# A change to a kernel

A Trainium2 kernel in raw Bass. Each change is traced through the code before it is run; then its result is given, and at the end why.

## The inputs

The reference program's inputs, by name, type and shape:

~~~text
x: float32 [8, 1024, 1024]
ctx_512: float32 [8, 64, 256]
L0_xattn_Wq: float32 [1024, 1024]
L0_xattn_Wkv_expand: float32 [2048, 256]
L0_xattn_Wout: float32 [1024, 1024]
L0_ffn_weight: bfloat16 [1024, 1024]
~~~

## The kernel

This version passes the check below. Parts that the changes do not touch are left out, as marked.

~~~python
from contextlib import ExitStack
import concourse.bass as bass
from concourse import mybir
F32 = mybir.dt.float32
F16 = mybir.dt.float16
BF16 = mybir.dt.bfloat16
U32 = mybir.dt.uint32
ALU = mybir.AluOpType
ACT = mybir.ActivationFunctionType
AX = mybir.AxisListType
ROWS_MAX = bass.bass_isa.ReduceOp.max
P = 128
# ... lines 13 to 16 left out
M_SCALE = 2.0 ** -20
N_SCALE = 2.0 ** -14
# ... lines 19 to 23 left out
ROUND_UNDER = 2.0 ** 20 - 4.0
ROUND_UNDER = 2.0 ** 20 - 4.0
ROUND_LEAST = 1.5 * 2.0 ** 14
# ... lines 27 to 29 left out
def xattn_ffn_kernel(nc, x, ctx, Wq, Wkv, Wout, Wffn, out):
    B, S, H = x.shape
    SK, L = ctx.shape[1:]
    NH = H // HD
    NP = NH // 2
    CT = H // P
    LT = L // P
    TB = S // P
    T = B * TB
    KEYS = B * SK
    HALF = 512
    REST = SK - 1
    RH = NH // 2 * REST
# ... lines 43 to 45 left out
    with ExitStack() as scope:
        def sb(name, shape, dt):
            return scope.enter_context(nc.sbuf_tensor(name, shape, dt))
        def sem(name):
            return scope.enter_context(nc.semaphore(name))
        x1_dram = nc.dram_tensor("x1_scratch", [T * P, H], F32, kind="Internal").ap()
        kv_dram = nc.dram_tensor("kv_scratch", [2, P, 2 * NP, KEYS], F16, kind="Internal").ap()
        wq_stack = sb("wq_stack", [P, NH, H], F16)
# ... lines 54 to 58 left out
        w8_raw = sb("w8_raw", [P, CT, H], BF16)
# ... lines 60 to 75 left out
        xt_blocks = [blocks(i) for i in (5, 8)]
        pt_blocks = [blocks(i) for i in (10, 11)]
        ident = sb("ident", [P, P], F32)
        ident_bf = sb("ident_bf", [P, P], BF16)
        ident_half = sb("ident_half", [P, P], F16)
# ... lines 81 to 86 stand in the diff
        from_f16 = sb("from_f16", [P, 4], F32)
        score_scale = sb("score_scale", [P, 1], F32)
        out_scale = sb("out_scale", [P, 1], F32)
        small = sb("small", [P, 16], F32)
        stats_a = sb("stats_a", [P, 2, 6], F32)
        stats_b = sb("stats_b", [P, 3, 6], F32)
        mv_a = [sb(f"mv_a{i}", [P, 2], F32) for i in (0, 1)]
        mv_b = sb("mv_b", [P, 2], F32)
        veps = [sb(f"veps_x{i}", [P, 1], F32) for i in (0, 1)]
        rstd = [sb(f"rstd_x{i}", [P, 1], F32) for i in (0, 1)]
        neg_mean = [sb(f"neg_mean{i}", [P, 1], F32) for i in (0, 1)]
        wait_carrier = sb("wait_carrier", [P, 1], F32)
        w_amax = sb("w_amax", [P, CT], F32)
# ... lines 100 to 102 left out
        mean1 = sb("mean1", [P, T], F32)
        var1 = sb("var1", [P, T], F32)
        rstd1 = sb("rstd1", [P, T], F32)
        peak1 = sb("peak1", [P, T], F32)
        quant_ab = sb("quant_ab", [P, 2 * T], F32)
        quant_a, quant_b = quant_ab[:, 0:T], quant_ab[:, T:2 * T]
        w_spread = quant_ab[:, 0:P]
        spread = tile_space[:, 9, 0:P]
        quant_a20, quant_b20 = ident[:, 0:T], ident[:, T:2 * T]
        ps_all = scope.enter_context(nc.psum_tensor("ps_all", [P, 4 * H], F32))
        ps_s, ps_o, ps_x, ps_p = (ps_all[:, i * H:(i + 1) * H] for i in range(4))
# ... lines 114 to 128 left out
        PEAK_PS = [ps_p[:, 0:2 * P], ps_s[:, 0:P], ps_o[:, 0:P], ps_p[:, 0:P]]
# ... lines 130 to 152 left out
        dve_step = sem("dve_step")
# ... lines 154 to 170 left out
        grow_full = [sem("grow_full0"), sem("grow_full1")]
# ... lines 172 to 187 left out
        kept = sem("kept")
# ... lines 189 to 193 left out
        rstd1_ready = sem("rstd1_ready")
# ... lines 195 to 201 left out
        w_magnitude = sem("w_magnitude")
        x_amax_rows = sem("x_amax_rows")
        x_amax_turned = sem("x_amax_turned")
        o_part = sem("o_part")
        last_p_turned = sem("last_p_turned")
# ... lines 207 to 215 stand in the diff
        v_ready = sem("v_ready")
        v_first = sem("v_first")
        y_half = sem("y_half")
        y_part = sem("y_part")
        end_sum = sem("end_sum")
        r_ready = sem("r_ready")
        r_full = sem("r_full")
        rt_ready = sem("rt_ready")
        rows_turned = [sem(f"rows_turned{k}") for k in range(4)]
        evens_turned = [sem(f"evens_turned{k}") for k in range(4)]
        y_full = sem("y_full")
        y_ready = sem("y_ready")
# ... lines 228 to 239 stand in the diff
        flat_n = flat(n_buf)
        v_t, a_t = ([flat_n[:, i * 2048:(i + 1) * 2048].bitcast(F32) for i in (k, k + 1)] for k in (0, 2))
        r_t = [tile_space[:, 10, :].bitcast(BF16)[:, i * H:(i + 1) * H] for i in (0, 1)]
        rt_t = [tile_space[:, 11, :].bitcast(BF16)[:, i * H:(i + 1) * H] for i in (0, 1)]
        y_t = [tile_space[:, 12, :].bitcast(BF16)[:, i * H:(i + 1) * H] for i in (0, 1)]
        rows_buf, turned_buf = (wq_stack[:].rearrange("p h c -> p (h c)")[:, i:i + 4 * H].bitcast(BF16)
                                .rearrange("p (k c) -> p k c", k=4) for i in (0, 4 * H))
        KEPT = T - TB
        kept_x1 = [wq_stack[:].rearrange("p h c -> p (h c)")[:, i * 2 * H:(i + 1) * 2 * H].bitcast(F32) for i in range(4, 8)] + [
            wo_t[:, 1].rearrange("p j c -> p (j c)")[:, i * 2 * H:(i + 1) * 2 * H].bitcast(F32) for i in range(4)]
# ... lines 250 to 255 stand in the diff
            return kept_x1[t - KEPT] if isinstance(t, int) and t >= KEPT else x1[e]
# ... lines 257 to 263 stand in the diff
        ORDER0 = "soxsoxposxpos"
        SLOTS0 = [(ps_s, ps_o, ps_x, ps_p)["soxp".index(k)] for k in ORDER0]
        EARLIER0 = [max((m for m in range(n) if ORDER0[m] == ORDER0[n]), default=None) for n in range(13)]
        KV_USES = (3, 4, 5, 6, 9, 10, 11, 12)
        PEAKS_AT = 4
        WOUT_PS = [(ps_o, ps_p, ps_x)[i] for i in (0, 1, 2, 0, 1, 2, 1, 0)]
        WOUT_AT = {1: 4, 2: 5, 3: 6, 4: 7}
        FIRST_PAIR_AT, SECOND_PAIR_AT = 5, 8
        def is_step(tt, n):
            return isinstance(tt, int) and tt == n
        QUAD = CT // 2
        grow_ps = [ps_p, ps_x]
        AMAX_AT = {(1, 2): (0, 1), (1, 3): (2, 3), (1, 4): (4, 5), (1, 5): (6, 7)}
        QUANT_AT = {(3 + a // 2, 2 + a % 2 * 2): a for a in range(CT)}
        def uses(b, grown, c):
            return b * CT + grown * QUAD + c // 2
# ... lines 280 to 310 left out
        def _(sp):
# ... lines 312 to 363 left out
            def next_k(b):
                sp.wait_ge(grow_full[1], uses(b - 1, 0, CT - 1) + 1)
                load_k(lambda s: kv_dram[s, :, 0:NP, bass.ds(b * SK, SK)])
            def next_v(b):
                sp.wait_ge(grow_full[1], uses(b - 1, 1, CT - 1) + 1)
# ... lines 369 to 373 left out
            def step(b, tt, e, t):
                known = isinstance(t, int)
# ... lines 376 to 378 left out
                if is_step(tt, 3 if b == 0 else 0) and not (known and t >= T - TB):
                    next_k(b + 1)
                if is_step(tt, 5) and not (known and t >= T - TB):
                    next_v(b + 1)
                if not known or t + 2 < T:
                    sp.wait_ge(x_lo, t + 3)
                    if not known or t + 4 < T:
                        load_x(xa, got_xa, t + 4, e)
                    turn_x(t + 2, e)
                if not known or t + 1 < T:
                    sp.wait_ge(p_lo, t + 2)
# ... lines 390 to 395 stand in the diff
            for b in range(B):
                batch(sp, b, step, unroll=b in (0, B - 1))
            def load_x1(t, i):
                sp.dma_start(x2[i], x1_dram[bass.ds(t * P, P), :]).then_inc(got_x1[i], 16)
            def store_out(t, i):
                sp.wait_ge(sum_ready, t + 1)
                sp.dma_start(out_rows[bass.ds(t * P, P), :], x2_at(t, i)).then_inc(out_stored[i], 16)
            def reload(q, i):
                sp.wait_ge(out_stored[i], q * 16 + 16)
                load_x1((q + 1) * X2 + i, i)
# ... lines 406 to 410 left out
            sp.wait_ge(x1_done, KEPT)
            for t in (8, 9, 12, 13, 14, 15):
                load_x1(t, t)
            sp.wait_ge(x1_done, T)
            for t in (10, 11):
# ... lines 416 to 433 stand in the diff
                if t % 2 == 1 and 2 * BY_DMA <= t + 3 < T:
                    turn_evens((t + 3) // 2)
                store_out(t, t % X2)
                if X2 <= t + X2 - 1 < KEPT:
                    reload((t - 1) // X2, (t - 1) % X2)
            for k in range(2):
                cols = slice((1 - k) * HALF, (2 - k) * HALF)
                sp.wait_ge(end_sum, k + 1)
                sp.dma_start(out_rows[(T - 1) * P:T * P, cols], kept_x1[TB - 1][:, cols]).then_inc(out_stored[X2 - 1], 16)
            for i in range(X2):
                sp.wait_ge(out_stored[i], 16 * (T // X2) + (16 if i == X2 - 1 else 0))
# ... lines 445 to 447 left out
        def _(pool):
# ... lines 449 to 457 left out
            nc.gpsimd.tensor_copy(ident_bf[:], ident[:]).then_inc(const_made, 1)
# ... lines 459 to 462 left out
                nc.gpsimd.tensor_tensor(rstd[e][:], veps[e][:], minus_half[:, 0:1], ALU.pow).then_inc(rstd_ready, 1)
            with pool.Fori(0, T // 2) as j:
                inverse_deviation(2 * j, 0)
                inverse_deviation(2 * j + 1, 1)
            for k, part in enumerate((slice(0, T - TB), slice(T - TB, T - 1), slice(T - 1, T))):
# ... lines 468 to 473 stand in the diff
            with pool.Fori(0, T // X2 - 1) as q:
                for i in range(X2):
                    add_y(q * X2 + i, i)
            for i in range(X2 - 1):
                add_y(T - X2 + i, i)
        @block.tensor
        def _(pe):
            use = [0]
            def next_slot():
# ... lines 483 to 485 left out
                if before in KV_USES:
                    pe.wait_ge(kv_read, KV_USES.index(before) + 1)
                elif before is not None:
                    pe.wait_ge(turned_read, sum(k not in KV_USES for k in range(before + 1)))
# ... lines 490 to 492 left out
            to = next_slot()
            for lt in range(LT):
                for a in range(KEYS // P):
                    mm = nc.tensor.transpose(to[:, (lt * 4 + a) * P:(lt * 4 + a + 1) * P],
                                             ctx_f[:, a, lt * P:(lt + 1) * P], ident[:])
            mm.then_inc(turned, 1)
            def turn_wkv(q):
                pe.wait_ge(got_wkv[q], 16)
                to = next_slot()
                for lt in range(LT):
                    for a in range(4):
                        mm = nc.tensor.transpose(to[:, (lt * 4 + a) * P:(lt * 4 + a + 1) * P],
                                                 wkv_f[:, 4 * q + a, lt * P:(lt + 1) * P], ident[:])
                mm.then_inc(turned, 1)
            def expand(g2):
# ... lines 508 to 510 left out
                to = next_slot()
                for half in range(2):
                    g = 2 * g2 + half
                    for lt in range(LT):
                        mm = nc.tensor.matmul(to[:, half * HALF:(half + 1) * HALF],
# ... lines 516 to 518 left out
            def turn_peaks(i):
                pe.wait_ge(peak_rows, i + 1)
                for k in range(2 if i == 0 else 1):
                    mm = nc.tensor.transpose(PEAK_PS[i][:, k * P:(k + 1) * P], peak_spread[i][:, k * P:(k + 1) * P], ident[:])
# ... lines 523 to 544 left out
            def make_m(ct, n, keys=lambda s, j: k_rows[:, s, j, :]):
                to = grow_ps[ct % 2]
                if not is_step(n, 0):
                    pe.wait_ge(grow_free[ct % 2], n)
                for j in range(NP):
                    for i, (ws, ks) in enumerate(PASSES):
                        for k, rows in enumerate((EVEN, ODD)):
                            h = 2 * j + k
                            mm = nc.tensor.matmul(to[:, place(h) * SK:(place(h) + 1) * SK],
# ... lines 554 to 560 left out
            def turn_wout(j):
                pe.wait_ge(got_wout[3], 16)
                pe.wait_ge(*WOUT_FREE[j])
                for a in range(CT):
                    mm = nc.tensor.transpose(WOUT_PS[j][:, a * P:(a + 1) * P], wout_f[:, a, j * P:(j + 1) * P], ident[:])
                mm.then_inc(wout_full, 1)
            def make_n_pair(b, m):
# ... lines 568 to 571 left out
                for i, (vs, ws) in enumerate(PASSES):
                    for half in range(2):
                        cols = slice(half * HALF, (half + 1) * HALF)
                        for q, j in enumerate((2 * m, 2 * m + 1)):
                            keys = (EVEN, ODD)[q]
                            for k, rows in enumerate((EVEN, ODD)):
                                mm = nc.tensor.matmul(grow_ps[k][keys, cols], v_rows[rows, vs, j, :],
                                                      wo_t[rows, ws, j, cols],
                                                      start=(i == 0), stop=(i == len(PASSES) - 1))
                                if i == len(PASSES) - 1 and half == 1 and q == 1:
                                    mm.then_inc(grow_full[k], 1)
            def scores(left, weave=lambda c: None, ready=lambda c: None, mask=False):
                for c in range(CT):
# ... lines 585 to 590 left out
                    for i, (ls, rs) in enumerate(PASSES):
                        for half in range(2):
                            mm = nc.tensor.matmul(ps_s[:, half * HALF:half * HALF + RH],
# ... lines 594 to 597 left out
                    if c == CT - 1:
                        mm.then_inc(s_full, 1)
                    weave(c + 1)
            def split_product(to, left, right, full, weave=lambda c: None, ready=lambda c: None, block=lambda c: c):
                for c in range(CT):
                    ready(c)
                    j = block(c)
                    for i, (ls, rs) in enumerate(PASSES):
                        for half in range(2):
                            cols = slice(half * HALF, (half + 1) * HALF)
                            mm = nc.tensor.matmul(to[:, cols], left[:, ls, j * P:(j + 1) * P], right[:, rs, j, cols],
                                                  start=(c == 0 and i == 0),
                                                  stop=(c == CT - 1 and i == len(PASSES) - 1))
                    if c == CT - 1:
                        mm.then_inc(full, 1)
                    weave(c + 1)
            def turn(to, tile, full, by=ident):
# ... lines 615 to 625 stand in the diff
            def step(b, tt, e, t):
                known = isinstance(t, int)
                last = known and t >= T - TB
                n_here = is_step(tt, 0)
                if n_here:
                    pe.wait_ge(got_v, 32 * b + 128)
                if not known or t + 1 < T:
                    m_last = is_step(tt, TB - 1)
                    m_next = is_step(tt, TB - 2) and not last
                    pe.wait_ge(x_turned, 16 * t + 32)
                    pe.wait_ge(s_read, t + 1)
                    if m_next:
# ... lines 638 to 640 left out
                        if b >= 3:
                            pe.wait_ge(w8_ready, 2 * (b - 2))
# ... lines 643 to 655 left out
                    def m_chunk(c):
                        if m_last:
                            pe.wait_ge(grow_free[c % 2], uses(b + 1, 0, c) + 1)
# ... lines 659 to 673 left out
                elif known and t == T - 1:
                    for k, cols in enumerate(LAST_COLS):
                        if k == 2:
                            pe.wait_ge(x1_ready, t + 1)
                        for c in range(CT):
                            for i, (ls, rs) in enumerate(PASSES):
                                mm = nc.tensor.matmul(LAST_PS[k][:, cols], pt_buf[e][:, ls, c * P:(c + 1) * P],
# ... lines 681 to 688 left out
                else:
                    def n_chunk(c):
                        if n_here:
                            pe.wait_ge(grow_free[c % 2], uses(b, 1, c) + 1)
                    if known and t == 0:
                        pe.wait_ge(wout_lo, CT)
# ... lines 695 to 708 left out
            def first_chunk(c):
# ... lines 710 to 712 left out
                elif c + 2 < CT:
                    if c == PEAKS_AT + 1:
                        pe.wait_ge(peak_read, 4)
                        first_m(c + 1)
                    first_m(c + 2)
            scores(xt_buf[0], ready=first_chunk, mask=True)
            for j in range(1, 4):
# ... lines 720 to 742 stand in the diff
                    if k == 0 and between is not None:
                        between()
                mm.then_inc(y_full, 1)
            def linear_pair(q, i):
                t = q * 8 + 2 * i
                k = q * 4 + i
                known = isinstance(k, int)
                if known and k >= BY_DMA:
# ... lines 751 to 781 stand in the diff
                linear_pair(k // 4, k % 4)
        @block.scalar
        def _(act):
            def copy_out(n, to):
                act.wait_ge(turned, n + 1)
                nc.scalar.activation(to, SLOTS0[n][:].rearrange("p (a k) -> p a k", a=2),
                                     ACT.Copy).then_inc(turned_read, 1)
            def split_wq_hi(i):
                pairs = slice(2 * i, 2 * i + 2)
                nc.scalar.activation(wq_nat[0][:, pairs, :], wq_f[:, pairs, :], ACT.Copy,
                                     scale=to_f16[:, 0:1]).then_inc(wq_hi, 1)
            def copy_wkv(n, q):
                copy_out(n, wkv_t[:, :, q * HALF:(q + 1) * HALF])
            def split_kv_hi(n, to, col):
                act.wait_ge(turned, n + 1)
                nc.scalar.activation(to, SLOTS0[n][:].rearrange("p (a k) -> p a k", a=2),
                                     ACT.Copy, scale=to_f16[:, col:col + 1]).then_inc(kv_hi, 1)
# ... lines 799 to 802 left out
            def sum_wout(a):
# ... lines 804 to 806 left out
                nc.scalar.activation(unread[a % 2], wout_f[:, a, :], ACT.Abs, accum_out=peaks[:, a:a + 1]).then_inc(wout_sum, 1)
            def split_wout_hi(j):
                act.wait_ge(wout_full, j + 1)
                nc.scalar.activation(wo_t[:, 0, j, :], WOUT_PS[j][:], ACT.Copy, scale=to_f16[:, 2:3]).then_inc(wout_hi, 1)
            def take_n(c, n):
                act.wait_ge(grow_full[c % 2], n + 1)
                nc.scalar.activation(n_buf[:, 0, n_block(c), :], grow_ps[c % 2][:], ACT.Copy,
                                     scale=N_SCALE).then_inc(grow_hi[c % 2], 1)
            def take_m(c, n):
                act.wait_ge(grow_full[c % 2], n + 1)
                nc.scalar.activation(keys_of(0, c), rest_of(grow_ps[c % 2][:]), ACT.Copy,
                                     scale=M_SCALE).then_inc(grow_hi[c % 2], 1)
            def x_high(t, e):
# ... lines 820 to 822 left out
                nc.scalar.activation(x_rows2[:, 0, :], xn[e], ACT.Copy, scale=XN_SCALE).then_inc(x_hi, 1)
            def p_high(t):
# ... lines 825 to 827 left out
                nc.scalar.activation(p_rows2[:, 0, :], pr, ACT.Copy, scale=P_SCALE).then_inc(p_hi, 1)
            def exponentials(t):
                act.wait_ge(s_read, t + 1)
                nc.scalar.activation(ex, sub, ACT.Exp, scale=score_scale[:]).then_inc(exp_done, 1)
            def deviations(t, e):
                act.wait_ge(mean_ready, t + 1)
                nc.scalar.activation(dev[e], x1_at(t, e), ACT.Abs, bias=neg_mean[e][:]).then_inc(dev_ready, 1)
            def quotients(a, t):
                act.wait_ge(w_scale_made, 1)
                act.wait_ge(p_lo, t + 1)
                if a > 0:
                    act.wait_ge(w8_ready, a)
                nc.scalar.activation(sub, w8_raw[:, a, :], ACT.Copy, scale=small[:, 5:6]).then_inc(w_quot, 1)
            def w_magnitudes(a, t):
# ... lines 842 to 851 stand in the diff
                first = known and t == 0
                here = is_step(tt, 0)
                piece = QUANT_AT.get((b, tt))
                grow = is_step(tt, TB - 2) and not last
                grow_n = lambda c: take_n(c, uses(b, 1, c))
                grow_m = lambda c: take_m(c, uses(b + 1, 0, c))
                if first:
                    for c in range(4):
                        grow_n(c)
                if here and not first:
# ... lines 862 to 913 left out
            nc.scalar.activation(tile_space[:, 9, :], tile_space[:, 11, :], ACT.Abs, accum_out=peaks[:, 9:10]).then_inc(wkv_sum, 1)
# ... lines 915 to 935 left out
            for c in range(4, CT):
# ... lines 937 to 941 left out
            exponentials(0)
            for j in range(3, 6):
                split_wout_hi(j)
            p_high(0)
            split_wout_hi(6)
# ... lines 947 to 970 stand in the diff
                act.wait_ge(y_full, t + 1)
                if not first:
# ... lines 973 to 1001 stand in the diff
                    scaled(t, t % 2)
            act.wait_ge(sum_ready, T - 2)
            for k in range(2):
                cols = slice((1 - k) * HALF, (2 - k) * HALF)
                act.wait_ge((y_half, y_full)[k], (1, T)[k])
                nc.scalar.activation(y_t[1][:, cols], y_ps[1][:, cols], ACT.Copy,
                                     scale=small[:, 8:9]).then_inc(y_part, 1)
        @block.vector
        def _(dve):
            steps = [0]
            def then(ins):
                steps[0] += 1
                ins.then_inc(dve_step, 1)
                dve.wait_ge(dve_step, steps[0])
            def powers(cols, n, to=AMAX_TO):
# ... lines 1017 to 1020 left out
                nc.vector.reciprocal(to_f16[:, cols], from_f16[:, cols]).then_inc(scales_made, 1)
# ... lines 1022 to 1030 left out
            def split_wq_lo(i):
                pairs = slice(2 * i, 2 * i + 2)
                dve.wait_ge(wq_hi, i + 1)
                nc.vector.scalar_tensor_tensor(out=wq_nat[1][:, pairs, :], in0=wq_f[:, pairs, :], scalar=to_f16[:, 0:1],
                                               in1=wq_nat[0][:, pairs, :], op0=ALU.mult,
                                               op1=ALU.subtract).then_inc(wq_split, 1)
# ... lines 1037 to 1086 left out
            def mask_scores(t):
                dve.wait_ge(s_full, t + 1)
                for half in range(2):
                    bank = rest_scores[:, half]
                    mm = nc.vector.tensor_tensor(bank, bank, causal[:, 1:SK].unsqueeze(1).to_broadcast([P, NH // 2, REST]),
# ... lines 1092 to 1333 left out
            for n, cols in enumerate(LAST_COLS):
                dve.wait_ge((o_part, o_part, o_full)[n], (1, 2, T)[n])
                nc.vector.scalar_tensor_tensor(out=kept_x1[TB - 1][:, cols], in0=LAST_PS[n][:, cols], scalar=out_scale[:],
                                               in1=xr[1][:, cols], op0=ALU.mult,
                                               op1=ALU.add).then_inc((end_step, end_step, x1_ready)[n], 1)
                dve.wait_ge((end_step, end_step, x1_ready)[n], (1, 4, T + 1)[n])
                nc.vector.bn_stats(stats_b[:, n, :], kept_x1[TB - 1][:, cols]).then_inc(b_stats, 1)
                for k, what in enumerate((ALU.max, ALU.min)):
                    nc.vector.tensor_reduce(edge[:, 3 * k + n:3 * k + n + 1], kept_x1[TB - 1][:, cols], AX.X,
                                            what).then_inc(end_step, 1)
# ... lines 1344 to 1347 left out
            nc.vector.tensor_scalar(var1[:, T - 1:T], mv_b[:, 1:2], LN_EPS, None, ALU.add).then_inc(var1_ready, 1)
            nc.vector.tensor_copy(mean1[:, T - 1:T], mv_b[:, 0:1]).then_inc(kept, 1)
            dve.wait_ge(end_step, 8)
            nc.vector.tensor_reduce(edge[:, 0:1], edge[:, 0:3], AX.X, ALU.max).then_inc(end_step, 1)
            nc.vector.tensor_reduce(edge[:, 3:4], edge[:, 3:6], AX.X, ALU.min).then_inc(end_step, 1)
            dve.wait_ge(end_step, 10)
            nc.vector.tensor_tensor(edge[:, 0:1], edge[:, 0:1], mv_b[:, 0:1], ALU.subtract).then_inc(end_step, 1)
            nc.vector.tensor_tensor(edge[:, 3:4], mv_b[:, 0:1], edge[:, 3:4], ALU.subtract).then_inc(end_step, 1)
            dve.wait_ge(end_step, 12)
            nc.vector.tensor_tensor(peak1[:, T - 1:T], edge[:, 0:1], edge[:, 3:4], ALU.max).then_inc(x1_done, 1)
            dve.wait_ge(rstd1_ready, 3)
            dve.wait_ge(x1_done, T)
            then(nc.vector.tensor_tensor(quant_a[:], peak1[:], rstd1[:], ALU.mult))
            then(nc.vector.tensor_reduce(small[:, 2:3], quant_a[:], AX.X, ALU.max))
# ... lines 1362 to 1434 stand in the diff
                quantise_pair(k // 4, k % 4)
            for k in range(2):
                cols = slice((1 - k) * HALF, (2 - k) * HALF)
                dve.wait_ge(y_part, k + 1)
                nc.vector.tensor_tensor(kept_x1[TB - 1][:, cols], kept_x1[TB - 1][:, cols], y_t[1][:, cols],
                                        ALU.add).then_inc(end_sum, 1)
# ... lines 1441 to 1459 left out
~~~

## The check

Each version is built for the chip and then run in the instruction-level simulator with its race detector on. The run must end, and the outputs must be finite and agree with the reference within bounds. A version can fail by a data race, a semaphore race, a deadlock, NaN or inf, wrong values, a read of memory that it has not written, or a refusal by the build. The simulator fills memory that was never written with NaN and refuses most reads of bytes that still belong to an earlier tile.

## Change 1, to the kernel above

~~~diff
--- before.py
+++ after.py
@@ -81,6 +81,7 @@
         causal = sb("causal", [P, SK], F32)
         causal_bf = sb("causal_bf", [P, SK], BF16)
         minus_half = sb("minus_half", [P, T], F32)
+        y_bias = sb("y_bias", [P, 4], F32)
         peaks = sb("peaks", [P, 10], F32)
         amax4_all = sb("amax4_all", [P, 4], F32)
         to_f16 = sb("to_f16", [P, 4], F32)
@@ -207,9 +208,12 @@
         last_p_ready = sem("last_p_ready")
         end_step = sem("end_step")
         w8_ready = sem("w8_ready")
-        w8_full = sem("w8_full")
-        w8_read = sem("w8_read")
+        w8_turned = sem("w8_turned")
         quant_ready = sem("quant_ready")
+        y_made = sem("y_made")
+        y_turned = sem("y_turned")
+        y_copied = sem("y_copied")
+        rows_quant = sem("rows_quant")
         a_done = sem("a_done")
         got_x1 = [sem(f"got_x1_{i}") for i in range(16)]
         u_ready = sem("u_ready")
@@ -228,12 +232,11 @@
         sum_ready = sem("sum_ready")
         out_stored = [sem(f"out_stored{i}") for i in range(16)]
         w8_t = wo_t[:, 0].bitcast(BF16)
-        w8_ps = [to[:, i:i + HALF].bitcast(BF16) for to in (ps_x, ps_p) for i in (0, HALF)]
         last_p_ps = [to[:, 0:HALF].bitcast(F16) for to in (ps_x, ps_p)]
         LAST_COLS = (slice(0, HALF), slice(HALF, HALF + HALF // 2), slice(HALF + HALF // 2, H))
         LAST_PS = (ps_s, ps_s, ps_o)
-        W8_COPIES, W8_LATE_COPIES = (0, 1, 2, 4, 5), (3, 6, 7)
-        GAP_MATMULS = (14, 3, 3)
+        W8_AT = {1: (0, 1), 2: (2, 3), 3: (4, 5), 4: (6, 7)}
+        GAP_MATMULS = 4
         X2 = 16
         x2_m = flat(m_buf).bitcast(F32).rearrange("p (i h) -> p i h", h=H)
         x2 = [x2_m[:, i, :] for i in range(8)] + [tile_space[:, i, :] for i in range(8)]
@@ -250,6 +253,19 @@
         BY_DMA = 24
         even_rows, even_turned = (flat_n[:, i:i + 4 * H].bitcast(BF16).rearrange("p (k c) -> p k c", k=4)
                                   for i in (8 * H, 12 * H))
+        Y_ORDER = (2, 3, 0, 1)
+        y_rows = [wq_stack[:].rearrange("p h c -> p (h c)")[:, i * 2 * H:(i + 1) * 2 * H].bitcast(F32) for i in range(4)]
+        Y_PS = (ps_s, ps_x, ps_p, ps_x)
+        entry_u_t, yt_copy = ([flat_n[:, i:i + 2 * H].bitcast(F32) for i in (k, k + 2 * H)] for k in (8 * H, 12 * H))
+        FIRST_HALF, SECOND_HALF, WHOLE = slice(0, HALF), slice(HALF, H), slice(0, H)
+        ENTRY = ((0, FIRST_HALF), (0, SECOND_HALF), (1, FIRST_HALF), (1, SECOND_HALF), (2, WHOLE), (3, WHOLE))
+        ENTRY_BY_DVE = (0, 4)
+        ENTRY_VALUES = len(ENTRY) - len(ENTRY_BY_DVE)
+        entry_y = (ps_p, ps_x, yt_copy[0], yt_copy[1])
+        ENTRY_TILES = 4
+        BEHIND_ENTRY = len(ENTRY) - ENTRY_TILES + 1
+        NATURAL = 10
+        VALUES_BY_DVE = (4, 6, 8)
         def late_odd(n):
             return isinstance(n, int) and n % 2 == 1 and n >= 2 * BY_DMA
         def x1_at(t, e):
@@ -257,7 +273,7 @@
         def x2_at(t, i):
             return kept_x1[t - KEPT] if isinstance(t, int) and t >= KEPT else x2[i]
         def tile_of(n, parity):
-            return n if isinstance(n, int) and n < 2 else n + 1 if parity == 0 else n - 1
+            return n if isinstance(n, int) and n < NATURAL else n + 1 if parity == 0 else n - 1
         y_ps = [ps_all[:, 0:H], ps_all[:, HALF:HALF + H]]
         r_ps = ps_all[:, 3 * HALF:4 * HALF].bitcast(BF16)
         u_ps = [ps_x, ps_p]
@@ -390,6 +406,13 @@
                     load_x(xr, got_xr, t + 1, 1 - e)
                     if not (known and t + 2 == T):
                         turn_p(t + 1, 1 - e)
+                if known and t >= T - TB:
+                    for a in W8_AT.get(tt, ()):
+                        sp.wait_ge(w8_ready, CT)
+                        for k in range(2):
+                            sp.wait_ge(grow_full[k], uses(b, 1, CT - 2 + k) + 1)
+                        sp.dma_start_transpose(w8_t[:, a, :].rearrange("p (c r) -> p c r", r=P),
+                                               w8_raw[:, a, :]).then_inc(w8_turned, 16)
                 if b == 0 and tt in (2, 4):
                     sp.wait_ge(k_stored, 32)
                     load_w8(tt // 2 - 1)
@@ -416,18 +439,17 @@
                 load_x1(t, t)
             def turn_rows(t):
                 k = t // 2
-                sp.wait_ge(r_ready, t)
+                sp.wait_ge(r_ready, (t if t < NATURAL else t - 1) + BEHIND_ENTRY)
                 if k >= 5:
                     sp.wait_ge(y_full, 2 * k - 6)
                 sp.dma_start_transpose(turned_buf[:, k % 4].rearrange("p (c r) -> p c r", r=P),
                                        rows_buf[:, k % 4]).then_inc(rows_turned[k % 4], 16)
             def turn_evens(k):
-                sp.wait_ge(r_ready, 2 * k + 2)
+                sp.wait_ge(r_ready, 2 * k + 1 + BEHIND_ENTRY)
                 if k >= BY_DMA + 4:
                     sp.wait_ge(y_full, 2 * k - 7)
                 sp.dma_start_transpose(even_turned[:, k % 4].rearrange("p (c r) -> p c r", r=P),
                                        even_rows[:, k % 4]).then_inc(evens_turned[k % 4], 16)
-            turn_rows(3)
             for t in range(T - 1):
                 if t % 2 == 0 and t + 5 < T:
                     turn_rows(t + 5)
@@ -468,6 +490,22 @@
                 pool.wait_ge(var1_ready, k + 1)
                 nc.gpsimd.tensor_tensor(rstd1[:, part], var1[:, part], minus_half[:, part],
                                         ALU.pow).then_inc(rstd1_ready, 1)
+                if k == 0:
+                    pool.wait_ge(rstd1_ready, 1)
+                    nc.gpsimd.tensor_tensor(y_bias[:], mean1[:, 0:4], rstd1[:, 0:4], ALU.mult).then_inc(rows_quant, 1)
+                    pool.wait_ge(rows_quant, 1)
+                    nc.gpsimd.tensor_scalar(y_bias[:], y_bias[:], -1.0, None, ALU.mult).then_inc(rows_quant, 1)
+            pool.wait_ge(quant_ready, 1)
+            pool.wait_ge(kept, 2 * T - 1)
+            nc.gpsimd.tensor_tensor(quant_a[:], rstd1[:], small[:, 7:8].to_broadcast([P, T]), ALU.mult).then_inc(rows_quant, 1)
+            pool.wait_ge(rows_quant, 3)
+            nc.gpsimd.tensor_tensor(quant_b[:], mean1[:], quant_a[:], ALU.mult).then_inc(rows_quant, 1)
+            pool.wait_ge(rows_quant, 4)
+            nc.gpsimd.tensor_scalar(quant_b[:], quant_b[:], -1.0, None, ALU.mult).then_inc(rows_quant, 1)
+            pool.wait_ge(rows_quant, 5)
+            pool.wait_ge(y_turned, 4)
+            nc.gpsimd.tensor_scalar(quant_a20, quant_a[:], ROUND_UNDER, None, ALU.mult).then_inc(rows_quant, 1)
+            nc.gpsimd.tensor_scalar(quant_b20, quant_b[:], ROUND_UNDER, None, ALU.mult).then_inc(rows_quant, 1)
             def add_y(t, i):
                 pool.wait_ge(y_ready, t + 1)
                 nc.gpsimd.tensor_tensor(x2_at(t, i), x2_at(t, i), y_t[i % 2], ALU.add).then_inc(sum_ready, 1)
@@ -615,11 +653,6 @@
                 for c in range(CT):
                     mm = nc.tensor.transpose(to[:, c * P:(c + 1) * P], tile[:, c * P:(c + 1) * P], by[:])
                 mm.then_inc(full, 1)
-            def turn_w8(a):
-                pe.wait_ge(w8_ready, a + 1)
-                if a >= 4:
-                    pe.wait_ge(w8_read, (W8_COPIES + W8_LATE_COPIES).index(a - 4) + 1)
-                turn(w8_ps[a % 4], w8_raw[:, a, :], w8_full, ident_bf)
             def turn_last_p(s):
                 pe.wait_ge((p_hi, p_lo)[s], T)
                 turn(last_p_ps[s], p_rows2[:, s, :], last_p_turned, ident_half)
@@ -720,23 +753,34 @@
                 turn_wout(j)
             for b in range(B):
                 batch(pe, b, step, unroll=(b == B - 1))
-            for a in range(6):
-                turn_w8(a)
-            def turn_r(count, m, buf, first=False):
+            def turn_r(count, m, buf):
                 pe.wait_ge(r_ready, count)
-                if not first:
+                if not is_step(m, 0):
                     pe.wait_ge(rt_ready, m)
                 turn(r_ps, r_t[buf], r_full, ident_bf)
+            def w8_at(c, half):
+                return w8_t[:, 4 * half:4 * half + 4, c * P:(c + 1) * P]
+            def y_at(e, half):
+                return y_ps[e][:, half * HALF:(half + 1) * HALF].rearrange("p (a r) -> p a r", r=P)
+            def first_linear():
+                for c in range(CT):
+                    if c % 4 == 0:
+                        pe.wait_ge(r_ready, c // 4 + 1)
+                    for half in range(2):
+                        mm = nc.tensor.matmul(y_at(0, half), rt_t[0][:, c * P:(c + 1) * P], w8_at(c, half),
+                                              start=(c == 0), stop=(c == CT - 1))
+                mm.then_inc(y_full, 1)
             def linear(t, e, left, between=None):
                 for k in range(2):
                     half = k ^ e
-                    cols = slice(half * HALF, (half + 1) * HALF)
                     if k == 0 and not (isinstance(t, int) and t < 2):
                         pe.wait_ge(y_ready, t - 1)
                     if k == 1 and not is_step(t, 0):
                         pe.wait_ge(y_ready, t)
                     for c in range(CT):
-                        mm = nc.tensor.matmul(y_ps[e][:, cols], left[:, c * P:(c + 1) * P], w8_t[:, c, cols],
+                        if k == 0 and c % 4 == 0 and is_step(t, 1):
+                            pe.wait_ge(r_ready, 3 + c // 4)
+                        mm = nc.tensor.matmul(y_at(e, half), left[:, c * P:(c + 1) * P], w8_at(c, half),
                                               start=(c == 0), stop=(c == CT - 1))
                     if k == 0 and is_step(t, T - 1):
                         mm.then_inc(y_half, 1)
@@ -751,31 +795,38 @@
                     pe.wait_ge(evens_turned[i], (k - BY_DMA) // 4 * 16 + 16)
                     linear(t, 0, even_turned[:, i])
                 else:
-                    pe.wait_ge(rt_ready, k + 2)
+                    if known and k == 1:
+                        pe.wait_ge(r_ready, 5)
+                    else:
+                        pe.wait_ge(rt_ready, k - 1)
                     linear(t, 0, rt_t[(i + 1) % 2])
-                pe.wait_ge(rows_turned[i], q * 16 + 16 if i else q * 16)
+                if known and k == 1:
+                    pe.wait_ge(r_ready, 6)
+                else:
+                    pe.wait_ge(rows_turned[i], q * 16 + 16 if i > 1 else q * 16)
                 linear(t + 1, 1, turned_buf[:, i],
-                       None if known and k + 1 >= BY_DMA else lambda: turn_r(t + 4, k + 2, i % 2))
+                       None if known and k + 1 >= BY_DMA else
+                       lambda: turn_r((t + 2 if known and t + 3 < NATURAL else t + 3) + BEHIND_ENTRY, k - 1, i % 2))
+            def turn_y(n):
+                pe.wait_ge(y_made, n + 1)
+                turn(Y_PS[n], y_rows[n], y_turned)
+            pe.wait_ge(end_step, 4)
+            turn_y(0)
+            turn_y(1)
             pe.wait_ge(x_amax_rows, 1)
             nc.tensor.transpose(ps_o[:, 0:P], spread, ident[:]).then_inc(x_amax_turned, 1)
-            def run_on(n, to):
-                for k in range(n):
-                    nc.tensor.matmul(to, ident_bf[:], w8_raw[:, k % CT, 0:HALF], start=True, stop=True)
+            turn_y(2)
+            pe.wait_ge(y_copied, 2)
+            turn_y(3)
             pe.wait_ge(x1_ready, T + 1)
-            turn_w8(6)
-            run_on(GAP_MATMULS[0], ps_all[:, 3 * HALF:4 * HALF])
-            turn_w8(7)
-            run_on(GAP_MATMULS[1], ps_all[:, 3 * HALF:4 * HALF])
-            turn_r(1, 0, 0, True)
-            run_on(GAP_MATMULS[2], ps_all[:, 0:HALF])
-            pe.wait_ge(w8_read, CT)
-            pe.wait_ge(rt_ready, 1)
-            linear(0, 0, rt_t[0], lambda: turn_r(2, 1, 1))
-            pe.wait_ge(rt_ready, 2)
-            linear(1, 1, rt_t[1], lambda: turn_r(4, 2, 0))
-            for i in range(1, 4):
-                linear_pair(0, i)
-            with pe.Fori(1, (BY_DMA - 1) // 4) as q:
+            for k in range(GAP_MATMULS):
+                nc.tensor.matmul(ps_all[:, 3 * HALF:4 * HALF], ident_bf[:], w8_raw[:, k, 0:HALF], start=True, stop=True)
+            pe.wait_ge(w8_turned, 16 * CT)
+            first_linear()
+            linear(1, 1, rt_t[1])
+            for k in range(1, 8):
+                linear_pair(k // 4, k % 4)
+            with pe.Fori(2, (BY_DMA - 1) // 4) as q:
                 for i in range(4):
                     linear_pair(q, i)
             for k in range((BY_DMA - 1) // 4 * 4, T // 2):
@@ -842,10 +893,6 @@
                 act.wait_ge(w_value, a + 1)
                 act.wait_ge(p_lo, t + 2)
                 nc.scalar.activation(sub, ps_p[:], ACT.Abs, scale=ROUND_UNDER).then_inc(w_magnitude, 1)
-            def copy_w8(a):
-                act.wait_ge(w8_full, a + 1)
-                nc.scalar.activation(w8_t[:, :, a * P:(a + 1) * P], w8_ps[a % 4].rearrange("p (c o) -> p c o", c=CT),
-                                     ACT.Copy).then_inc(w8_read, 1)
             def step(b, tt, e, t):
                 known = isinstance(t, int)
                 last = known and t >= T - TB
@@ -947,24 +994,48 @@
             split_wout_hi(7)
             for b in range(B):
                 batch(act, b, step, unroll=True)
-            for a in W8_COPIES:
-                copy_w8(a)
+            act.wait_ge(rows_quant, 2)
+            for n, t in enumerate(Y_ORDER):
+                act.wait_ge(got_x1[t], 16)
+                nc.scalar.activation(y_rows[n], x2[t], ACT.Identity, bias=y_bias[:, t:t + 1],
+                                     scale=rstd1[:, t:t + 1]).then_inc(y_made, 1)
+            for n in range(2):
+                act.wait_ge(y_turned, n + 1)
+                nc.scalar.activation(yt_copy[n], Y_PS[n], ACT.Copy).then_inc(y_copied, 1)
+            act.wait_ge(quant_ready, 1)
+            def entry_magnitudes(k):
+                t, cols = ENTRY[k]
+                if t < 2:
+                    act.wait_ge(y_turned, 3 + t)
+                else:
+                    act.wait_ge(r_ready, 2 * t - 2)
+                nc.scalar.activation(entry_u_t[t % 2][:, cols], entry_y[t][:, cols], ACT.Abs,
+                                     scale=small[:, 9:10]).then_inc(u_ready, 1)
+            def entry_values(k):
+                t, cols = ENTRY[k]
+                if t >= 2:
+                    act.wait_ge(a_done, 2 * t - 2)
+                nc.scalar.activation(v_t[t % 2][:, cols], entry_y[t][:, cols], ACT.Copy,
+                                     scale=small[:, 7:8]).then_inc(v_ready, 1)
             def magnitudes(n, j):
                 e = j % 2
-                t, i = tile_of(n, e), tile_of(j, e) if isinstance(n, int) and n < 2 else j + 1 - 2 * e
+                t, i = tile_of(n, e), tile_of(j, e) if isinstance(n, int) and n < NATURAL else j + 1 - 2 * e
                 if not (isinstance(t, int) and t >= KEPT):
                     act.wait_ge(got_x1[i], (t - i) * (16 // X2) + 16)
-                if not (isinstance(n, int) and n < 2):
-                    act.wait_ge(r_ready, n - 1)
+                if isinstance(n, int) and n < ENTRY_TILES + 2:
+                    act.wait_ge(rows_quant, 7)
+                    act.wait_ge(r_ready, 4)
+                else:
+                    act.wait_ge(r_ready, n - 2 + BEHIND_ENTRY)
                 nc.scalar.activation(u_ps[e], x2_at(t, i), ACT.Abs, bias=quant_b20[:, bass.ds(t, 1)],
                                      scale=quant_a20[:, bass.ds(t, 1)]).then_inc(u_ready, 1)
             def values(n, j):
                 e = j % 2
-                if isinstance(n, int) and n == 1:
-                    t, i = 1, 1
+                t, i = tile_of(n, e), tile_of(j, e) if isinstance(n, int) and n < NATURAL else j + 1 - 2 * e
+                if isinstance(n, int) and n < ENTRY_TILES + 2:
+                    act.wait_ge(a_done, 6)
                 else:
-                    t, i = tile_of(n, e), j + 1 - 2 * e
-                    act.wait_ge(a_done, n - 1)
+                    act.wait_ge(a_done, n - 2 + BEHIND_ENTRY)
                 nc.scalar.activation(v_t[e], x2_at(t, i), ACT.Identity, bias=quant_b[:, bass.ds(t, 1)],
                                      scale=quant_a[:, bass.ds(t, 1)]).then_inc(v_ready, 1)
             def scaled(t, e, first=False):
@@ -973,29 +1044,39 @@
                     act.wait_ge(sum_ready, t - 1)
                 nc.scalar.activation(y_t[e], y_ps[e], ACT.Copy, scale=small[:, 8:9]).then_inc(y_ready, 1)
             AHEAD = 5
-            act.wait_ge(w8_read, len(W8_COPIES))
+            entry_magnitudes(0)
+            for k in range(1, 4):
+                entry_magnitudes(k)
+                entry_values(k)
+            entry_magnitudes(4)
             act.wait_ge(quant_ready, 2)
-            for t in range(AHEAD):
-                if t == 1:
-                    for a in W8_LATE_COPIES:
-                        copy_w8(a)
-                    act.wait_ge(w8_read, CT)
-                magnitudes(t, t)
-                if t >= 1:
-                    values(t, t)
-            act.wait_ge(quant_ready, 3)
+            scaled(0, 0, True)
+            entry_magnitudes(5)
+            entry_values(5)
+            scaled(1, 1, True)
+            magnitudes(4, 4)
+            magnitudes(5, 5)
+            scaled(2, 0)
+            values(5, 5)
+            magnitudes(6, 6)
+            scaled(3, 1)
+            magnitudes(7, 7)
+            values(7, 7)
+            magnitudes(8, 8)
+            scaled(4, 0)
+            magnitudes(9, 9)
+            values(9, 9)
             def step2(t, i, first=False):
                 ahead = (i + AHEAD) % X2
                 scaled(t, i % 2, first)
                 magnitudes(t + AHEAD, ahead)
                 if not late_odd(t + AHEAD):
                     values(t + AHEAD, ahead)
-            for t in range(2):
-                step2(t, t, True)
+            step2(5, 5)
             with act.Fori(0, T // X2 - 2) as q:
-                for i in range(2, 2 + X2):
+                for i in range(6, 6 + X2):
                     step2(q * X2 + i, i % X2)
-            for t in range(T - 2 * X2 + 2, T):
+            for t in range(T - 2 * X2 + 6, T):
                 if t + AHEAD < T:
                     step2(t, t % X2)
                 elif t < T - 1:
@@ -1362,73 +1443,94 @@
             nc.vector.tensor_copy(spread, small[:, 2:3].to_broadcast([P, P])).then_inc(x_amax_rows, 1)
             dve.wait_ge(x_amax_turned, 1)
             then(nc.vector.tensor_reduce(small[:, 3:4], ps_o[:, 0:P], AX.X, ALU.max))
-            dve.wait_ge(kept, 2 * T - 1)
             then(nc.vector.tensor_scalar(small[:, 6:7], small[:, 3:4], 1.0 / E4M3_MAX, 1e-12, ALU.mult, ALU.max))
             then(nc.vector.reciprocal(small[:, 7:8], small[:, 6:7]))
-            then(nc.vector.tensor_scalar(quant_a[:], rstd1[:], small[:, 7:8], None, ALU.mult))
-            then(nc.vector.scalar_tensor_tensor(out=quant_b[:], in0=mean1[:], scalar=-1.0, in1=quant_a[:], op0=ALU.mult,
-                                                op1=ALU.mult))
-            nc.vector.tensor_scalar(quant_a20, quant_a[:], ROUND_UNDER, None, ALU.mult).then_inc(quant_ready, 1)
-            nc.vector.tensor_scalar(quant_b20, quant_b[:], ROUND_UNDER, None, ALU.mult).then_inc(quant_ready, 1)
+            nc.vector.tensor_scalar(small[:, 9:10], small[:, 7:8], ROUND_UNDER, None, ALU.mult).then_inc(quant_ready, 1)
             nc.vector.tensor_scalar(small[:, 8:9], small[:, 6:7], small[:, 4:5], None, ALU.mult).then_inc(quant_ready, 1)
-            def first_values(t, e=0):
+            entry_to = (rt_t[0], rt_t[1], rt_t[0], turned_buf[:, 1])
+            for k, (t, cols) in enumerate(ENTRY):
+                if k in ENTRY_BY_DVE:
+                    if t < 2:
+                        dve.wait_ge(y_turned, 3 + t)
+                    then(nc.vector.tensor_scalar(v_t[t % 2][:, cols], entry_y[t][:, cols], small[:, 7:8], None, ALU.mult))
+                else:
+                    dve.wait_ge(v_ready, k if k < 4 else k - 1)
+                dve.wait_ge(u_ready, k + 1)
+                nc.vector.scalar_tensor_tensor(out=a_t[t % 2][:, cols], in0=entry_u_t[t % 2][:, cols], scalar=ROUND_LEAST,
+                                               in1=v_t[t % 2][:, cols], op0=ALU.max, op1=ALU.add).then_inc(a_done, 1)
+                dve.wait_ge(a_done, k + 1)
+                if t == 2:
+                    dve.wait_ge(y_full, 1)
+                nc.vector.scalar_tensor_tensor(out=entry_to[t][:, cols], in0=entry_u_t[t % 2][:, cols], scalar=ROUND_LEAST,
+                                               in1=a_t[t % 2][:, cols], op0=ALU.max, op1=ALU.subtract).then_inc(r_ready, 1)
+            def values(t, e=0):
                 if t < KEPT:
+                    dve.wait_ge(rows_quant, 5)
                     dve.wait_ge(got_x1[t % X2], t // X2 * 16 + 16)
                 nc.vector.tensor_scalar(v_t[e], x2_at(t, t % X2), quant_a[:, t:t + 1], quant_b[:, t:t + 1], ALU.mult,
                                         ALU.add).then_inc(v_first, 1)
-            def shifted(t, e, first=False):
-                dve.wait_ge(u_ready, t + 1)
-                if first:
-                    dve.wait_ge(v_first, 1)
-                elif late_odd(t):
-                    dve.wait_ge(v_first, 2 + (t - 2 * BY_DMA) // 2)
+            def shifted(n, e):
+                known = isinstance(n, int)
+                dve.wait_ge(u_ready, n + BEHIND_ENTRY)
+                if known and n in VALUES_BY_DVE:
+                    dve.wait_ge(v_first, VALUES_BY_DVE.index(n) + 1)
+                elif late_odd(n):
+                    dve.wait_ge(v_first, len(VALUES_BY_DVE) + 1 + (n - 2 * BY_DMA) // 2)
+                elif known:
+                    dve.wait_ge(v_ready, ENTRY_VALUES + sum(m not in VALUES_BY_DVE and not late_odd(m) for m in range(ENTRY_TILES, n + 1)))
                 else:
-                    dve.wait_ge(v_ready, t - (t - 2 * BY_DMA) // 2 if isinstance(t, int) and t >= 2 * BY_DMA else t)
+                    dve.wait_ge(v_ready, ENTRY_VALUES + n - ENTRY_TILES + 1 - len(VALUES_BY_DVE))
                 nc.vector.scalar_tensor_tensor(out=a_t[e], in0=u_ps[e], scalar=ROUND_LEAST, in1=v_t[e], op0=ALU.max,
                                                op1=ALU.add).then_inc(a_done, 1)
             def rounded(n, e, to):
-                dve.wait_ge(a_done, n + 1)
+                dve.wait_ge(a_done, n + BEHIND_ENTRY)
                 nc.vector.scalar_tensor_tensor(out=to, in0=u_ps[e], scalar=ROUND_LEAST, in1=a_t[e], op0=ALU.max,
                                                op1=ALU.subtract).then_inc(r_ready, 1)
-            def copy_rt(m, buf, tiles_done=None):
-                dve.wait_ge(r_full, m + 1)
-                if tiles_done is not None:
-                    dve.wait_ge(y_full, tiles_done)
+            def copy_rt(k, buf):
+                dve.wait_ge(r_full, k - 1)
+                dve.wait_ge(y_full, 2 if is_step(k, 2) else 2 * k - 3)
                 nc.vector.tensor_copy(rt_t[buf], r_ps).then_inc(rt_ready, 1)
-            first_values(0)
-            shifted(0, 0, True)
-            rounded(0, 0, r_t[0])
-            copy_rt(0, 0)
-            shifted(1, 1)
-            rounded(1, 1, r_t[1])
-            shifted(2, 0)
-            copy_rt(1, 1)
-            rounded(2, 0, rows_buf[:, 1])
-            shifted(3, 1)
-            dve.wait_ge(r_full, 1)
-            rounded(3, 1, r_t[0])
+            def first_pair(k):
+                n = 2 * k + 2
+                if n in VALUES_BY_DVE:
+                    values(n)
+                shifted(n, 0)
+                if k >= 3:
+                    dve.wait_ge(r_full, k - 2)
+                rounded(n, 0, r_t[k % 2])
+                if k == 1:
+                    copy_rt(k + 1, k % 2)
+                shifted(n + 1, 1)
+                if k > 1:
+                    copy_rt(k + 1, k % 2)
+                rounded(n + 1, 1, rows_buf[:, (k + 1) % 4])
             def quantise_pair(q, i):
                 k = q * 4 + i
-                by_dma = isinstance(k, int) and k + 1 >= BY_DMA
+                known = isinstance(k, int)
+                by_dma = known and k + 1 >= BY_DMA
                 shifted(2 * k + 2, 0)
-                if not (isinstance(k, int) and k >= BY_DMA):
-                    copy_rt(k + 1, (i + 1) % 2, {1: 1, 2: 2}[k] if isinstance(k, int) and k < 3 else 2 * k - 3)
-                if not (isinstance(k, int) and k < 4):
+                if not (known and (k >= BY_DMA or 2 * k < NATURAL)):
+                    copy_rt(k, (i + 1) % 2)
+                if i != 0:
                     dve.wait_ge(rows_turned[(i + 1) % 4], q * 16)
+                elif not is_step(q, 1):
+                    dve.wait_ge(rows_turned[(i + 1) % 4], q * 16 - 16)
                 rounded(2 * k + 2, 0, rows_buf[:, (i + 1) % 4])
                 if by_dma:
-                    first_values(2 * k + 2, 1)
+                    values(2 * k + 2, 1)
                 shifted(2 * k + 3, 1)
                 if by_dma:
                     if k + 1 >= BY_DMA + 4:
                         dve.wait_ge(evens_turned[(i + 1) % 4], (k + 1 - BY_DMA) // 4 * 16)
                     rounded(2 * k + 3, 1, even_rows[:, (i + 1) % 4])
                 else:
-                    dve.wait_ge(r_full, k + 1)
+                    dve.wait_ge(r_full, k - 2)
                     rounded(2 * k + 3, 1, r_t[i % 2])
-            for i in range(1, 4):
-                quantise_pair(0, i)
-            with dve.Fori(1, (BY_DMA - 1) // 4) as q:
+            for k in range(1, 4):
+                first_pair(k)
+            for i in range(4):
+                quantise_pair(1, i)
+            with dve.Fori(2, (BY_DMA - 1) // 4) as q:
                 for i in range(4):
                     quantise_pair(q, i)
             for k in range((BY_DMA - 1) // 4 * 4, T // 2 - 1):
~~~

### Trace

1. Hunks in diff order.
- Adds `y_bias` [P,4] F32.
- Replaces `w8_full`/`w8_read` by `w8_turned`. Adds `y_made`, `y_turned`, `y_copied`, `rows_quant`.
- Drops `w8_ps` and the copy lists. Adds `W8_AT`, and `GAP_MATMULS` becomes 4.
- Adds `y_rows` (wq_stack 0..8H), `Y_PS`, `entry_u_t` (flat_n 8H..12H), `yt_copy` (12H..16H), `ENTRY`, and `BEHIND_ENTRY` = 3. `tile_of` stays natural below 10.
- SP: W8 goes through DMA transposes into `w8_t`. `turn_rows`/`turn_evens` get new counts, and `turn_rows(3)` is gone.
- Pool: makes `y_bias`, `quant_a`, `quant_b` and both `*20` arrays in `ident`.
- PE: `turn_w8` is gone. Adds `turn_y`, `first_linear`, a new w8 layout and new `linear_pair` counts.
- ACT: adds y rows, copies and entry magnitudes/values, with a new sequence.
- DVE: adds the entry loop, `values`, `first_pair` and new counts.

2. W8 layout. The transpose gives `w8_t[p, a, c*P+r]` = raw[r, a, c*P+p]. `w8_at(c, half)` takes four blocks a and chunk c, so the output column is a*P+r, and `y_at` views its bank the same way. That is 512 fp32 in one bank. Eight DMAs share `w8_turned`, but the only wait is for the full 128.

3. Is `w8_t` (wo_t[:,0]) free at tt=1 of the last batch? `uses(b,1,6)+1` = b*8+8 on both `grow_full`, which is the last N pair. `w8_ready` reaches 8, since `QUANT_AT` ends in batch 6. SP step 57 waits on PE work of step 56, whose x and p transposes SP issued by step 55. No cycle follows. The printed transposes all leave on SP, so there is one stream.

4. PSUM for the turns. `turn_y(0)` writes ps_s after `end_step` 4: the sums are stt 1, reduces 2 and 3, stt 4, so both ps_s reads are done. `turn_y(1)` takes ps_x, and the spread goes to bank 2. `turn_y(2)` takes ps_p, and `turn_y(3)` takes ps_x again after `y_copied` 2. With Y_ORDER (2,3,0,1), tile 0 is in ps_p, tile 1 in ps_x, and tiles 2 and 3 in `yt_copy`, which matches `entry_y`. `yt_copy` covers n_buf bytes. ACT writes it after `y_turned`, and the Trainium skill (TensorE page) has matmuls complete in program order, so the N reads are over.

5. Pool. Does it overwrite `ident` while PE still uses it? It waits `y_turned` 4, the last fp32 transpose. In-place steps are each preceded by waits on `rows_quant` 1, 3, 4 and 5. `quant_a` served DVE as scratch, and `quant_ready` 1 comes after those `then` waits. The moved `kept` wait covers mean1. For `y_bias`, mean1[0:4] is old when `var1_ready` 1 arrives; the exact writing lines are left out. All operands are SBUF.

6. Entry loop, six items.
- `u_ready` is k+1. `v_ready` is 1, 2, 3 for k=1..3 and 4 for k=5; items 0 and 4 are made by DVE.
- ACT item 4 waits `r_ready` 2, so `entry_u_t[0]` is free. Item 5 waits `r_ready` 4, and its value waits `a_done` 4.
- Tile 2 goes to `rt_t[0]` after `y_full` 1, and tile 3 to `turned_buf[:,1]`, inside y_rows[2], which was turned before.
- DVE reads `yt_copy[0]` with no direct `y_copied` wait. `v_ready` 2 follows `y_turned` 4, which follows `y_copied` 2.

7. Item 0 puts a question: both engines read ps_p[:, 0:512], bank 6. DVE has `dve.wait_ge(y_turned, 3 + t)` and then tensor_scalar. ACT has `act.wait_ge(quant_ready, 1)`, `y_turned` 3 and then Abs. Nothing orders them, and they may overlap in time. The Trainium skill (PSUM) counts two readers on one bank and quadrant as a collision. Both accesses are reads of finished bytes, so no value conflict exists. Whether the detector reports read against read is not shown. This stays open.

8. First tiles after entry. Tile n gives `r_ready` n+3.
- n=4 goes to r_t[1]. PE k=1 calls `turn_r(7, 0, 1)`. `copy_rt(2,1)` waits `r_full` 1 and `y_full` 2, and PE k=2 reads rt_t[1] after `rt_ready` 1.
- n=5 goes to rows_buf[2]. `turn_rows(5)` waits 8, and PE waits `rows_turned[2]` 16.
- n=6 goes to r_t[0], turned at 9. n=8 goes to r_t[1] with `r_full` 1, turned at 11.
- n=9 goes to rows_buf[0], and `turn_rows(9)` waits 12.
- n=10 is tile 11 in rows_buf[1]. `turn_rows(11)` waits 13 and `y_full` 4 (tile 3 consumed).
- n=11 is tile 10 in r_t[0], turned at 14.

9. Middle. In pair k=5, `copy_rt(5,0)` waits `r_full` 4 and `y_full` 7, and `rows_turned[2]` 16. At q=1, i=0 no rows wait is needed, because rows_buf[1] had no transpose yet. At q=2, i=0 the wait is 16, the k=5 transpose. For n=11 `v_ready` is 4+5=9, and the dynamic form n-2 gives 9 too. PE waits `rows_turned[1]` 16 at k=5 and `rows_turned[2]` 32 at k=6, which matches.

10. Last part. The first late odd n=49 waits `v_first` 4, after three early DVE values. `turn_evens(24)` waits 52 = 49+3. `turn_r` ends at m=21, and `copy_rt(23)` waits `r_full` 22. ACT's loop covers t 6..37, then 38 to the end. Slots match `(i+AHEAD) % X2`.

11. Deadlock around ACT. `magnitudes(7)` waits `r_ready` 8, which needs `copy_rt(2)` and so `r_full` 1 in linear(3); that needs `y_ready` 2, already given. `magnitudes(9)` waits `r_ready` 10, so `r_full` 2 in linear(5), which needs `y_ready` 4, given before. `magnitudes(11)` needs `r_full` 3 in linear(7), with `y_ready` 6 and 7 waited around it; the turn sits before the second wait. No cycle appears. u_ps[0] and u_ps[1] at n=4, 5 overwrite ps_x and ps_p only after `r_ready` 4, which covers DVE's item 0 read.

12. Gap matmuls write bank 3 after `x1_ready` T+1, past the last DVE read there. `first_linear` writes banks 0 and 1 after `y_copied` 2. Quantising after the transpose uses one global scale, with mean and rstd applied per row first, so the values agree up to rounding.

13. Weighing: counts, buffers and layouts all line up. The riskiest new access is the pair of reads of bank 6 in item 0. Their data is ordered by `y_turned` 3 and later writers by `r_ready` 4, while the readers themselves are unordered. A pass is the likelier forecast, with a bank-conflict report as the main alternative.

Verdict before the run: it passes the check (chance of passing: 70 in 100).

### Result

The version failed with a data race.

~~~text
PsumBankConflict: PSUM bank conflict (core 0): Activation READ(ps_all) and the earlier DVE READ(ps_all) both use PSUM bank 6, partitions 0-31, and nothing orders them: the earlier instruction is DVE instruction #1744 and engine Activation is only synchronized with DVE instructions through #1742.
Prior Instruction I-17017 : DVE TensorScalarPtr wait:S[y_turned]>=3 out=[dt.float32@n_buf_set:[[8192, 128], [1, 512]]] in=[dt.float32@ps_all_set+3072:[[4096, 128], [1, 512]], dt.float32@small_set+7:[[16, 128], [1, 1]]] op0=AluOpType.mult reverse0=False op1=AluOpType.bypass reverse1=False apply_transpose=False is_tensor_scalar_addr=False is_scalar_tensor_tensor=False is_tensor_tensor_scan=False negate_second_output=False  update:S[dve_step]++1
Current Instruction I-13164 : ACT Activation wait:S[y_turned]>=3 out=[dt.float32@n_buf_set+4096:[[8192, 128], [1, 512]]] in=[dt.float32@ps_all_set+3072:[[4096, 128], [1, 512]], 0, dt.float32@small_set+9:[[16, 128], [1, 1]], 0] func=ActivationFunctionType.Abs  update:S[u_ready]++1
~~~

## Trying a fix

Step 7 found this fault: DVE #1744, `TensorScalarPtr`, is item 0's value and I-13164 its `Abs`, both on bank 6 after `y_turned` 3. A repair can order the two reads; waiting for `u_ready` 1 on DVE suffices, since item 4 reads the SBUF tile `yt_copy[0]`.

~~~diff
--- before.py
+++ after.py
@@ -1453,4 +1453,5 @@
                     if t < 2:
                         dve.wait_ge(y_turned, 3 + t)
+                        dve.wait_ge(u_ready, k + 1)
                     then(nc.vector.tensor_scalar(v_t[t % 2][:, cols], entry_y[t][:, cols], small[:, 7:8], None, ALU.mult))
                 else:
~~~

`u_ready` 1 is raised by ACT's `Abs` itself, so the DVE read of bank 6 starts after it. That `Abs` needs only `quant_ready` 1 and `y_turned` 3, so no cycle forms and no count moves. ACT's next reads are in banks 7, 4 and 5, and its write of `ps_p` follows `r_ready` 4. The remaining risk is a second fault that the first one hid, in the left-out lines or the later counts. Chance of passing: 80 in 100.

The patched version passed the check.

The run confirms that with the added `u_ready` wait no conflict or second fault is reported in the simulator; the patched version was not run on a chip. The patch cures the fault. It gives up the overlap of the DVE's item 0 value with ACT's `Abs`; the split of work in `ENTRY_BY_DVE` stays. Reading item 0 from an SBUF copy, as item 4 does, would be another place to mend.

## Why change 1 failed

The rule is in the Trainium skill's PSUM page: ScalarE and VectorE may not access one bank and quadrant at once, and two reads collide too. Before the change the first value came from `x2_at` in SBUF, and the DVE read `u_ps` only after `u_ready`, so ACT and DVE never shared a bank there unordered. A chip would be harmed if the reads overlap, and once `quant_ready` 1 and `y_turned` 3 have been reached nothing keeps them apart: status 1004 and mostly wrong data, by that page.

The trace in hindsight. Step 7 found the exact pair, bank and missing order, then left it open: "Both accesses are reads of finished bytes, so no value conflict exists." That is false. The PSUM page it cites says that colliding reads mostly return wrong data, ScalarE read with VectorE read included. The check's text does not say whether the detector reports read against read, but that page counts such a pair as a hardware error, so the missing order was a fault whatever the detector did.

Step 13 named these unordered reads as the riskiest access and still forecast a pass.

Step 11 is right that `r_ready` 4 covers the DVE's item 0 read before `u_ps` is overwritten, but that orders a later writer and not the two readers. The counts in steps 3 and 8 to 10 hold, and the patched version passed with them unchanged.

To carry over. When a change splits work on one PSUM tile between ScalarE and VectorE, look for a wait that orders the two engines on each shared bank and quadrant, even if both only read. A shared wait on the producer does not order them.
